# A change to a kernel

A Trainium2 kernel in raw Bass. Each change is traced through the code before it is run; then its result is given, and at the end why.

## The inputs

From the reference program:

~~~python
kernel_name = 'mk_seq_preln_d1_jaxref_r2_c3e78d'
~~~

The reference program's inputs, by name, type and shape:

~~~text
L0_attn_x: float32 [2, 8192, 512]
L0_attn_Wq: float32 [512, 512]
L0_attn_bq: float32 [512]
L0_attn_Wk: float32 [512, 512]
L0_attn_bk: float32 [512]
L0_attn_Wv: float32 [512, 512]
L0_attn_bv: float32 [512]
L0_attn_Wg1: float32 [512, 16]
L0_attn_bg1: float32 [16]
L0_attn_Wg2: float32 [16, 512]
L0_attn_bg2: float32 [512]
L0_ffn_router_w: float32 [64, 512]
L0_ffn_w_gate: float32 [64, 512, 384]
L0_ffn_w_up: float32 [64, 512, 384]
L0_ffn_w_down: float32 [64, 384, 512]
L0_ffn_ws_gate_up: float32 [512, 768]
L0_ffn_ws_down: float32 [384, 512]
~~~

## The kernel

This version passes the check below. Parts that the changes do not touch are left out, as marked.

~~~python
import math
from contextlib import ExitStack
import concourse.bass as bass
from concourse import mybir
ACT = mybir.ActivationFunctionType
ALU = mybir.AluOpType
AX = mybir.AxisListType
f32, f32r, bf16, i32 = mybir.dt.float32, mybir.dt.float32r, mybir.dt.bfloat16, mybir.dt.int32
P = 128
DIM = 512
KC = DIM // P
H, D = 16, 32
C = 64
HC = C // 2
# ... lines 15 to 20 left out
NCH = TB // C
NBLK = NTOK // TB
E, TOPK, CAP = 64, 8, 256
F = 384
# ... lines 25 to 29 left out
SCALE = 1.0 / math.sqrt(D)
# ... lines 31 to 33 left out
WPART = KC * F
WCOLS = 3 * WPART
PIECES = ([slice(i * WPART // 2, (i + 1) * WPART // 2) for i in range(4)]
          + [slice(2 * WPART + i * DIM, 2 * WPART + (i + 1) * DIM) for i in range(FC)])
# ... lines 38 to 44 left out
        self.sem, self.n, self.early = sem, n, early
# ... lines 46 to 49 left out
        self.pair, self.odd = pair, odd
    def value(self, event, k=None, back=0):
        k = event.n - 1 if k is None else k
        return self.pair * (2 * event.n) + event.after(self.odd - back, k)
# ... lines 54 to 58 left out
def layer_kernel(nc, x, Wq, bq, Wk, bk, Wv, bv, Wg1, bg1, Wg2, bg2, router_w, w_gate, w_up, w_down,
# ... lines 60 to 66 left out
    with nc.allow_non_contiguous_dma(reason="small weights and per-row pieces"):
# ... lines 68 to 72 left out
def phase_tokens(nc, x_rows, Wq, bq, Wk, bk, Wv, bv, Wg1, bg1, Wg2, bg2, router_w, ws_gate_up,
                 ws_down, out_rows, norm_rows, table_dram):
    ctx = ExitStack()
    with ctx:
        def sb(name, shape, dt=f32):
            return ctx.enter_context(nc.sbuf_tensor(name, shape, dt))
        def sem(name):
            return ctx.enter_context(nc.semaphore(name))
        ident = sb("ident", [P, P])
        causal = sb("causal", [P, C])
        decay_mask = sb("decay_mask", [P, P])
        seg_start = sb("seg_start", [P, TB])
        before = sb("before", [P, P], bf16)
# ... lines 86 to 124 left out
        S = sb("S", [P, KC, D])
        U = sb("U", [P, KC, D])
        R = sb("R", [P, NCH, KC, D])
        MX = [sb(f"MX{i}", [P, 8]) for i in range(2)]
        PR = [sb(f"PR{i}", [P, 8, C]) for i in range(2)]
        SU = [sb(f"SU{i}", [P, 8]) for i in range(2)]
        RU = [sb(f"RU{i}", [P, 8]) for i in range(2)]
        AM = [sb(f"AM{i}", [P, 4, P]) for i in range(2)]
        WT = [sb(f"WT{i}", [P, 4, P]) for i in range(2)]
# ... lines 134 to 138 left out
        rs2 = sb("rs2", [P, NT])
        XR = sb("XR", [P, NT, ROW])
        LT = sb("LT", [E, TB])
        LG = sb("LG", [P, NT, E])
        rmx = sb("rmx", [P, NT])
        PB = sb("PB", [P, NT, E])
        rsu = sb("rsu", [P, NT])
        rre = sb("rre", [P, NT])
        top = sb("top", [P, NT, 8])
        RP = sb("RP", [P, NT, E])
        M = sb("M", [P, NT, E], bf16)
        PW = sb("PW", [P, NT, E])
        PO = sb("PO", [P, NT, E])
        VA = sb("VA", [P, NT, E])
        T1 = sb("T1", [P, NT, E])
        T2 = sb("T2", [P, NT, E])
        carry = sb("carry", [P, E])
        key8 = sb("key8", [P, NT, 8])
        slot8 = sb("slot8", [P, NT, 8], i32)
        tokf = sb("tokf", [P, NT])
        toki = sb("toki", [P, NT], i32)
        TG = sb("TG", [P, TB])
        WG = sb("WG", [P, TB])
        HT = [sb(f"HT{i}", [P, FC, TB], f32r) for i in "hl"]
        bank = [ctx.enter_context(nc.psum_tensor(f"bank{i}", [P, 512], f32)) for i in range(GB)]
        sa = ctx.enter_context(nc.psum_tensor("sa", [P, 2, 512], f32))
        pt_bank = ctx.enter_context(nc.psum_tensor("pt_bank", [P, 512], f32))
        ot_bank = ctx.enter_context(nc.psum_tensor("ot_bank", [P, 512], f32))
        begun = sem("begun")
        consts_made = sem("consts_made")
        consts_done = sem("consts_done")
        gate_clear = sem("gate_clear")
        weights_in = sem("weights_in")
        table_clear = sem("table_clear")
        rw_turned = sem("rw_turned")
        rw_ready = sem("rw_ready")
        w_high = sem("w_high")
        w_low = sem("w_low")
        pool_chain = sem("pool_chain")
        pe_apart, dve_apart, pool_apart = (sem(f"{e}_apart") for e in ("pe", "dve", "pool"))
        primed = []
        def event(name, n=1):
            primed.append(Event(sem(name), n, n))
            return primed[-1]
        x_loaded = event("x_loaded", 16)
        rows_stored = event("rows_stored", 16)
        out_stored = event("out_stored", 16)
        scattered = Event(sem("scattered"), 16 * TOPK * NT, 0)
        slots_used = event("slots_used")
        var1_ready = event("var1_ready")
        rstd1_ready = event("rstd1_ready")
        shift1_ready = event("shift1_ready")
        xn_ready = event("xn_ready")
        xt_filled = event("xt_filled", 2)
        xh_ready = event("xh_ready", 2)
        xl_ready = event("xl_ready", 2)
        g1_filled = event("g1_filled")
        g1_tanh = event("g1_tanh", 2)
        s1_ready = event("s1_ready")
        g2_filled = event("g2_filled", 2)
        th_ready = event("th_ready", 4)
        al_ready = event("al_ready")
        q_filled = event("q_filled", 2)
        q_ready = event("q_ready", 4)
        k_filled = event("k_filled", 2)
        k_ready = event("k_ready", 4)
        fs_ready = event("fs_ready")
        inverted = event("inverted")
        qd_half = event("qd_half")
        kd_half = event("kd_half")
        qd_ready = event("qd_ready")
        kd_ready = event("kd_ready")
        v_filled = event("v_filled", 2)
        v_ready = event("v_ready", 2)
        ktok_filled = event("ktok_filled", 2)
        ktok_ready = event("ktok_ready", 2)
        dk_filled = event("dk_filled", 2)
        r_ready = event("r_ready", 4)
        dk_used = event("dk_used")
        a_first = event("a_first", 4)
        scored = event("scored", 4)
        a_masked = event("a_masked", 4)
        max_ready = event("max_ready", 4)
        exped = event("exped", 4)
        p_ready = event("p_ready", 4)
        pt_filled = event("pt_filled", 4)
        w_ready = event("w_ready", 4)
        o_first = event("o_first", 4)
        ot_filled = event("ot_filled", 4)
        ot_evac = event("ot_evac", 4)
        at_filled = event("at_filled", 2)
        x2_ready = event("x2_ready", 2)
        var2_ready = event("var2_ready", 2)
        rstd2_ready = event("rstd2_ready", 2)
        x2n_ready = event("x2n_ready", 2)
        x2t_filled = event("x2t_filled", 2)
        x2h_ready = event("x2h_ready", 2)
        x2l_ready = event("x2l_ready", 2)
        rl_filled = event("rl_filled")
        lt_ready = event("lt_ready")
        rlt_filled = event("rlt_filled")
        logits_shifted = event("logits_shifted")
        router_exped = event("router_exped")
        m_ready = event("m_ready")
        rows_ready = event("rows_ready")
        pos_filled = event("pos_filled")
        pos_used = event("pos_used")
        slots_ready = event("slots_ready")
        gu_filled = event("gu_filled", 3)
        gu_tanh = event("gu_tanh", 3)
        gu_ready = event("gu_ready", 3)
        hh_ready = event("hh_ready", 3)
        hl_ready = event("hl_ready", 3)
        dn_filled = event("dn_filled", 2)
        out_ready = event("out_ready", 2)
        dve_chain = sem("dve_chain")
        READ = {"DK": (dk_used, 0), "G1": (g1_tanh, 1),
                "Qa": (q_ready, 1), "Qb": (q_ready, 3), "G2a": (th_ready, 1), "G2b": (th_ready, 3),
                "Ka": (k_ready, 1), "Kb": (k_ready, 3), "ATr0": (x2_ready, 0), "ATr1": (x2_ready, 1),
                "V0": (v_ready, 0), "V1": (v_ready, 1), "KTok0": (ktok_ready, 0), "KTok1": (ktok_ready, 1),
                "X2Ta": (x2l_ready, 0), "X2Tb": (x2l_ready, 1), "RL": (lt_ready, 0),
                "RLT": (logits_shifted, 0), "GU0": (gu_ready, 0),
                "GU1": (gu_ready, 1), "GU2": (gu_ready, 2), "DN0": (out_ready, 0), "DN1": (out_ready, 1)}
        XT_BANK = (sa[:, 0, :], pt_bank[:, :])
        S_COLS, A_COLS = slice(0, 4 * C), slice(4 * C, 8 * C)
        POS_COLS = slice(2 * P, 2 * P + 3 * E)
        def bank_of(job):
            return bank[BANK_OF[job]]
        def pieces_of(w, chunks, width):
            return [w[:, 0:chunks, i:i + TB] for i in range(0, width, TB)]
        stages = [QT[0], QT[1], KT[0], KT[1], QD, KD, V, X2, KTok, AL, EX]
        staged = []
        for w, src, chunks, width in ((wq, Wq, KC, DIM), (wk, Wk, KC, DIM), (wv, Wv, KC, DIM),
                                      (wsgu, ws_gate_up, KC, 2 * F), (wsd, ws_down, FC, DIM)):
            rows = src.rearrange("(c p) n -> p c n", p=P)
            for i, (high, low) in enumerate(zip(pieces_of(w[0], chunks, width), pieces_of(w[1], chunks, width))):
                st = stages[len(staged)]
                st = (st[:, :, :].rearrange("p a b -> p (a b)")[:, 0:chunks * TB].rearrange("p (c n) -> p c n", c=chunks))
                staged.append((st, high, low, rows[:, :, i * TB:(i + 1) * TB]))
        wg1_f = XR[:, 1, 0:KC * GP].rearrange("p (c n) -> p c n", c=KC)
        rw = XR[0:E, 0, 0:DIM]
        staged.append((wg1_f, wg1[0][:, :, :], wg1[1][:, :, :], None))
        WEIGHT_DMAS = 8
        piece_in = [sem(f"piece_in{i}") for i in range(len(staged) - 1)]
        block = ctx.enter_context(nc.Block())
        @block.sync
        def _(sp):
            def load_x(t):
                sp.dma_start(X[t.buf][:, :, :], x_rows[t.pair * 2 + t.odd, :, :, :]).then_inc(x_loaded.sem, 16)
            sp.wait_ge(begun, 1)
            load_x(Turn(0, 0))
            for (dst, _, _, src), come in zip(staged[:-1], piece_in):
                sp.dma_start(dst, src).then_inc(come, 16)
            sp.wait_ge(gate_clear, 1)
            sp.dma_start(wg1_f[:, :, 0:GH], Wg1.rearrange("(c p) n -> p c n", p=P)).then_inc(weights_in, 16)
            sp.dma_start(wg2[0:GH, :], Wg2).then_inc(weights_in, 16)
            sp.dma_start(rw, router_w).then_inc(weights_in, 16)
            for dst, src in ((bq4, bq), (bk4, bk), (b2, bg2)):
# ... lines 297 to 322 left out
        def _(pool):
# ... lines 324 to 339 left out
            for h in range(2):
                link(nc.gpsimd.affine_select(out=causal[h * C:(h + 1) * C, :], in_=causal[h * C:(h + 1) * C, :],
                                             compare_op=ALU.is_ge, fill=NEG, base=0, pattern=[[-1, C]],
                                             channel_multiplier=1))
            link(nc.gpsimd.memset(decay_mask[:, :], math.sqrt(D)))
            for h in range(2):
                link(nc.gpsimd.affine_select(out=decay_mask[h * C:(h + 1) * C, :],
                                             in_=decay_mask[h * C:(h + 1) * C, :], compare_op=ALU.is_gt,
                                             fill=0.0, base=0, pattern=[[0, 2], [1, C]], channel_multiplier=-1))
# ... lines 349 to 357 left out
            link(nc.gpsimd.memset(seg_start[:, :].rearrange("p (s t) -> p s t", t=HC)[:, :, 0:1], 1.0))
# ... lines 359 to 371 left out
            def decayed_q(t):
# ... lines 373 to 379 left out
                first = QD[:, :, :].rearrange("p c (n s) -> p (c n) s", s=C)[:, :, 0:HC]
                r = AL[:, :, :].rearrange("p c (n s) -> p (c n) s", s=C)[:, :, HC - 1]
                nc.gpsimd.tensor_tensor(first, first, bc(r, HC), ALU.mult).then_inc(qd_ready.sem, 1)
            def decayed_k(t):
                pool.wait_ge(k_ready.sem, t.value(k_ready))
                pool.wait_ge(inverted.sem, t.value(inverted))
                pool.wait_ge(scored.sem, t.value(scored, back=1))
# ... lines 387 to 391 left out
                first = KD[:, :, :].rearrange("p c (n s) -> p (c n) s", s=C)[:, :, 0:HC]
                m = FS[t.buf][:, :, :, 0].rearrange("p c n -> p (c n)")
                nc.gpsimd.tensor_tensor(first, first, bc(m, HC), ALU.mult).then_inc(kd_ready.sem, 1)
# ... lines 395 to 420 left out
        def _(act):
# ... lines 422 to 454 left out
            def ktok_evac(t, k):
                act.wait_ge(ktok_filled.sem, t.value(ktok_filled, k))
                act.wait_ge(dk_filled.sem, t.value(dk_filled, back=1))
                nc.scalar.activation(KTok[:, k, :], bank_of(f"KTok{k}")[:, :], ACT.Copy,
                                     scale=math.sqrt(D)).then_inc(ktok_ready.sem, 1)
# ... lines 460 to 565 left out
        def _(pe):
            seen = []
            def take(job, t, jobs):
                at = jobs.index(job)
                mine = BANK_OF[job]
                prior = [j for j in jobs[:at] if BANK_OF[j] == mine]
# ... lines 572 to 579 left out
                owner = t if (name not in PROJECT or jobs is PROJECT) else t.next()
                pe.wait_ge(ev.sem, owner.value(ev, k, back=back))
                return bank_of(job)
            def split_product(out, stationary, moving, first=True, last=True):
                (sh, sl), (mh, ml) = stationary, moving
                nc.tensor.matmul(out, sh, mh, start=first, stop=False)
                nc.tensor.matmul(out, sh, ml, start=False, stop=False)
                return nc.tensor.matmul(out, sl, mh, start=False, stop=last)
            def both(pair, *at):
                return [p[at] for p in pair]
            ALL = slice(None)
            def xt(t, k):
                b = XT_BANK[k]
                pe.wait_ge(xn_ready.sem, t.value(xn_ready))
                for a in range(2):
                    for tile in range(NT):
                        last = nc.tensor.transpose(b[:, a * TB + tile * P:a * TB + (tile + 1) * P],
                                                   XN[:, tile, (2 * k + a) * P:(2 * k + a + 1) * P], ident[:, :])
                last.then_inc(xt_filled.sem, 1)
            def gate1(t, jobs=JOBS):
                b = take("G1", t, jobs)
                o = t if jobs is PROJECT else t.next()
                pe.wait_ge(xl_ready.sem, o.value(xl_ready))
                for c in range(KC):
                    last = split_product(b[0:GP, 0:TB], both(wg1, ALL, c, ALL), both(XT, ALL, c, ALL), c == 0, c == KC - 1)
                last.then_inc(g1_filled.sem, 1)
            def gate2(t, k, jobs=JOBS):
                b = take("G2a" if k == 0 else "G2b", t, jobs)
                o = t if jobs is PROJECT else t.next()
                pe.wait_ge(s1_ready.sem, o.value(s1_ready))
                for a in range(2):
                    m = 2 * k + a
                    last = nc.tensor.matmul(b[:, a * TB:(a + 1) * TB], wg2[:, m * P:(m + 1) * P], s1[:, :], start=True, stop=True)
                last.then_inc(g2_filled.sem, 1)
            def project(t, k, w, filled, names, jobs=JOBS, parts=(0, 1)):
                b = take(names[k], t, jobs) if 0 in parts else bank_of(names[k])
                for a in parts:
                    m = 2 * k + a
                    for c in range(KC):
                        last = split_product(b[:, a * TB:(a + 1) * TB], both(w, ALL, c, slice(m * P, (m + 1) * P)),
                                             both(XT, ALL, c, ALL), c == 0, c == KC - 1)
                if 1 in parts:
                    last.then_inc(filled.sem, 1)
            def values(t, tile, jobs=JOBS, chunks=range(KC)):
                b = take(f"V{tile}", t, jobs) if 0 in chunks else bank_of(f"V{tile}")
                for c in chunks:
                    last = split_product(b[:, :], both(XT, ALL, c, slice(tile * P, (tile + 1) * P)), both(wv, ALL, c, ALL),
                                         c == 0, c == KC - 1)
                if KC - 1 in chunks:
                    last.then_inc(v_filled.sem, 1)
            def ktok(t, tile, jobs=JOBS):
                b = take(f"KTok{tile}", t, jobs)
                o = t if jobs is PROJECT else t.next()
                pe.wait_ge(kd_ready.sem, o.value(kd_ready))
                for g in range(KC):
                    last = nc.tensor.transpose(b[:, g * P:(g + 1) * P], KD[:, g, tile * P:(tile + 1) * P], ident[:, :])
                last.then_inc(ktok_filled.sem, 1)
            def state_updates(t, odd, jobs=JOBS):
                o = t if jobs is PROJECT else t.next()
                pe.wait_ge(ktok_ready.sem, o.value(ktok_ready))
                pe.wait_ge(v_ready.sem, o.value(v_ready))
                if odd == 0:
                    b = take("DK", t, jobs)
                else:
                    b = bank_of("DK")
                    pe.wait_ge(dk_filled.sem, o.value(dk_filled, 0))
                apart(pe, pe_apart)
                rows = slice(C * odd, C * odd + C)
                for c in range(odd, NCH, 2):
                    for h in range(H):
                        g, r = divmod(h, 4)
                        col = (c * KC + g) * D
                        last = nc.tensor.matmul(b[D * r:D * r + D, col:col + D],
                                                KTok[rows, c // 2, h * D:(h + 1) * D],
                                                V[rows, c // 2, h * D:(h + 1) * D], start=True, stop=True)
                last.then_inc(dk_filled.sem, 1)
            def scores(t, u):
                tile, half = divmod(u, 2)
                q, k, qd, kd = QT[t.buf], KT[t.buf], QD, KD
                def inter(rs):
                    for gl in range(2):
                        for cc in range(2):
                            at = (2 * tile + cc) * C
                            for kh in range(2):
                                for r in rs:
                                    rows, g = slice(D * r, D * r + D), 2 * half + gl
                                    part = C * cc + HC * kh
                                    col = A_COLS.start + (2 * (r // 2) + gl) * C
                                    last = nc.tensor.matmul(sa[part:part + HC, r % 2, col + HC * kh:col + C],
                                                            kd[rows, g, at + HC * kh:at + HC * kh + HC],
                                                            qd[rows, g, at + HC * kh:at + C], start=True, stop=True)
                    return last
                def intra():
# ... lines 673 to 684 stand in the diff
                    pe.wait_ge(xl_ready.sem, t.next().value(xl_ready, 0))
                pe.wait_ge(a_masked.sem, t.value(a_masked, u - 1))
                apart(pe, pe_apart)
                inter((0, 1)).then_inc(a_first.sem, 1)
                intra()
                pe.wait_ge(a_first.sem, t.value(a_first, u))
                apart(pe, pe_apart)
                inter((2, 3)).then_inc(scored.sem, 1)
            def turn_probs(t, u):
                pe.wait_ge(p_ready.sem, t.value(p_ready, u))
                pe.wait_ge(w_ready.sem, t.value(w_ready, u - 1) if u else t.value(w_ready, back=1))
                if u == 0:
                    pe.wait_ge(xl_ready.sem, t.next().value(xl_ready, 1))
                for hp in range(4):
                    last = nc.tensor.transpose(pt_bank[:, hp * P:(hp + 1) * P],
                                               PR[u % 2][:, 2 * hp:2 * hp + 2, :].rearrange("p a b -> p (a b)"), ident[:, :])
                last.then_inc(pt_filled.sem, 1)
            def outputs(t, u):
                tile, half = divmod(u, 2)
                pe.wait_ge(w_ready.sem, t.value(w_ready, u))
                if u % 2 == 0:
                    pe.wait_ge(r_ready.sem, t.value(r_ready, 2 * tile + 1))
                pe.wait_ge(ot_evac.sem, t.value(ot_evac, u - 1))
                if u == 0:
                    pe.wait_ge(pos_used.sem, t.value(pos_used, back=1))
                apart(pe, pe_apart)
                def intra(cc):
                    rows = slice(C * cc, C * cc + C)
                    for gl in range(2):
                        for r in range(4):
                            h, pair = 4 * (2 * half + gl) + r, 2 * (r // 2) + gl
                            col = gl * P + C * cc
                            last = nc.tensor.matmul(ot_bank[D * r:D * r + D, col:col + C], V[rows, tile, h * D:(h + 1) * D],
                                                    WT[u % 2][rows, pair, C * (r % 2):C * (r % 2) + C],
                                                    start=(cc == 0 and gl == 0), stop=(cc == 1), skip_group_check=True)
                    return last
                intra(0).then_inc(o_first.sem, 1)
                for cc in range(2):
                    c = 2 * tile + cc
                    for gl in range(2):
                        g = 2 * half + gl
                        col = gl * P + C * cc
                        for r in range(4):
                            nc.tensor.matmul(ot_bank[D * r:D * r + D, col:col + C], R[D * r:D * r + D, c, g, :],
                                             QD[D * r:D * r + D, g, c * C:(c + 1) * C],
                                             start=False, stop=(cc == 0), skip_group_check=True)
                pe.wait_ge(o_first.sem, t.value(o_first, u))
                apart(pe, pe_apart)
                intra(1).then_inc(ot_filled.sem, 1)
            def turn_out(t, tile):
                b = take(f"ATr{tile}", t, JOBS)
                pe.wait_ge(ot_evac.sem, t.value(ot_evac, 2 * tile + 1))
                for g in range(KC):
                    last = nc.tensor.transpose(b[:, g * P:(g + 1) * P], OTs[tile][:, g, :], ident[:, :])
                last.then_inc(at_filled.sem, 1)
            def x2t(t, tile):
                pe.wait_ge(x2n_ready.sem, t.value(x2n_ready, tile))
                for k in range(2):
                    name = "X2Ta" if k == 0 else "X2Tb"
                    b = take(name, t, JOBS) if tile == 0 else bank_of(name)
                    for a in range(2):
                        last = nc.tensor.transpose(b[:, a * TB + tile * P:a * TB + (tile + 1) * P],
                                                   XR[:, tile, (2 * k + a) * P:(2 * k + a + 1) * P], ident[:, :])
                    if tile == NT - 1:
                        last.then_inc(x2t_filled.sem, 1)
            def router(t):
                b = take("RL", t, JOBS)
                for c in range(KC):
                    if c % 2 == 0:
                        pe.wait_ge(x2l_ready.sem, t.value(x2l_ready, c // 2))
                    last = split_product(b[0:E, 0:TB], both(rwT, ALL, c, ALL), both(XT, ALL, c, ALL), c == 0, c == KC - 1)
                last.then_inc(rl_filled.sem, 1)
            def turn_logits(t):
                b = take("RLT", t, JOBS)
                pe.wait_ge(lt_ready.sem, t.value(lt_ready))
                apart(pe, pe_apart)
                for tile in range(NT):
                    last = nc.tensor.transpose(b[:, tile * E:(tile + 1) * E], LT[:, tile * P:(tile + 1) * P], ident[0:E, 0:E])
                last.then_inc(rlt_filled.sem, 1)
            def positions(t):
                b = ot_bank[:, POS_COLS]
                pe.wait_ge(m_ready.sem, t.value(m_ready))
                pe.wait_ge(pos_used.sem, t.value(pos_used, back=1))
                pe.wait_ge(ot_evac.sem, t.value(ot_evac))
                nc.tensor.matmul(b[:, 0:E], before[:, :], M[:, 0, :], start=True, stop=True)
                nc.tensor.matmul(b[:, E:2 * E], ones_b[:, :], M[:, 0, :], start=True, stop=False)
                nc.tensor.matmul(b[:, E:2 * E], before[:, :], M[:, 1, :], start=False, stop=True)
                nc.tensor.matmul(b[:, 2 * E:3 * E], ones_b[:, :], M[:, 0, :], start=True, stop=False)
                nc.tensor.matmul(b[:, 2 * E:3 * E], ones_b[:, :], M[:, 1, :], start=False, stop=True).then_inc(pos_filled.sem, 1)
            def gate_up(t, m):
                b = take(f"GU{m}", t, JOBS)
                for a in range(2):
                    for c in range(KC):
                        last = split_product(b[:, a * TB:(a + 1) * TB],
                                             both(wsgu, ALL, c, slice(a * F + m * P, a * F + (m + 1) * P)),
                                             both(XT, ALL, c, ALL), c == 0, c == KC - 1)
                last.then_inc(gu_filled.sem, 1)
            def down(t, tile, parts=range(FC)):
                b = take(f"DN{tile}", t, JOBS) if 0 in parts else bank_of(f"DN{tile}")
                for m in parts:
                    pe.wait_ge(hl_ready.sem, t.value(hl_ready, m))
                    last = split_product(b[:, :], both(HT, ALL, m, slice(tile * P, (tile + 1) * P)), both(wsd, ALL, m, ALL),
                                         m == 0, m == FC - 1)
                if FC - 1 in parts:
                    last.then_inc(dn_filled.sem, 1)
            pe.wait_ge(consts_made, 1)
            pe.wait_ge(consts_done, 1)
            pe.wait_ge(weights_in, 16 * WEIGHT_DMAS)
            for c in range(KC):
                last = nc.tensor.transpose(bank[0][:, c * E:(c + 1) * E], rw[:, c * P:(c + 1) * P], ident[0:E, 0:E])
            last.then_inc(rw_turned, 1)
            pe.wait_ge(rw_ready, 4)
            pe.wait_ge(w_low, len(staged) + 1)
# ... lines 798 to 869 left out
        def _(dve):
# ... lines 871 to 880 left out
            def mid(ap, n):
                return ap.unsqueeze(1).to_broadcast([ap.shape[0], n, ap.shape[1]])
            def segs(ap):
                return ap.rearrange("p c (s t) -> p (c s) t", t=HC)
            def norm1(t):
                dve.wait_ge(x_loaded.sem, t.value(x_loaded))
                for k in range(NT):
                    ins = v.bn_stats(st1[:, k, :], X[t.buf][:, k, :])
                link(ins)
                apart(dve, dve_apart)
                for k in range(NT):
                    ins = v.bn_aggr(mv1[:, k, :], st1[:, k, :])
                link(ins)
                v.tensor_scalar(ve1[:, :], mv1[:, :, 1], EPS, None, ALU.add).then_inc(var1_ready.sem, 1)
            def shift1(t):
                dve.wait_ge(rstd1_ready.sem, t.value(rstd1_ready))
                dve.wait_ge(xn_ready.sem, t.value(xn_ready, back=1))
                v.scalar_tensor_tensor(sh1[:, :], mv1[:, :, 0], -1.0, rs1[:, :], ALU.mult, ALU.mult).then_inc(shift1_ready.sem, 1)
            def silu1(t):
                dve.wait_ge(g1_tanh.sem, t.value(g1_tanh))
                dve.wait_ge(g2_filled.sem, t.value(g2_filled, back=1))
                v.scalar_tensor_tensor(s1[:, :], t1[:, :], 1.0, z1[:, :], ALU.add, ALU.mult).then_inc(s1_ready.sem, 1)
            def decays(t):
                dve.wait_ge(al_ready.sem, t.value(al_ready))
                dve.wait_ge(qd_ready.sem, t.value(qd_ready, back=1))
                v.memset(segs(EX[:, :, :])[:, :, 0:1], 0.0)
                link(v.tensor_copy(segs(EX[:, :, :])[:, :, 1:HC], segs(AL[:, :, :])[:, :, 0:HC - 1]))
                for m in range(KC):
                    ins = v.tensor_tensor_scan(EX[:, m, :], EX[:, m, :], seg_start[:, :], 0.0, ALU.mult, ALU.add)
                link(ins)
                link(v.tensor_tensor(AL[:, :, :], EX[:, :, :], AL[:, :, :], ALU.mult))
            def products(t):
                v.tensor_copy(FS[t.buf][:, :, :, :].rearrange("p c n a -> p (c n a)"),
                              segs(AL[:, :, :])[:, :, HC - 1]).then_inc(fs_ready.sem, 1)
                dve.wait_ge(fs_ready.sem, t.value(fs_ready))
            def inverse(t, m):
                ins = v.reciprocal(AL[:, m, :], AL[:, m, :])
                if m == KC - 1:
                    ins.then_inc(inverted.sem, 1)
                else:
                    link(ins)
            def values(t, k):
                dve.wait_ge(v_filled.sem, t.value(v_filled, k))
                if k == 0:
                    dve.wait_ge(ot_filled.sem, t.value(ot_filled, back=1))
                    dve.wait_ge(dk_filled.sem, t.value(dk_filled, back=1))
                v.tensor_tensor(V[:, k, :], bank_of(f"V{k}")[:, :], bvb[:, :], ALU.add).then_inc(v_ready.sem, 1)
            def state(t, chunks):
                dve.wait_ge(dk_filled.sem, t.value(dk_filled))
                dve.wait_ge(ot_filled.sem, t.value(ot_filled, back=1))
                for c in chunks:
                    mid_f, end_f = FS[t.buf][:, :, c, 0], FS[t.buf][:, :, c, 1]
                    if c == 0:
                        ins = v.scalar_tensor_tensor(R[:, c, :, :], S[:, :, :], keep[:, bass.ds(t.pair * 2 + t.odd, 1)],
                                                     bc(mid_f, D), ALU.mult, ALU.mult)
                    else:
                        ins = v.tensor_tensor(R[:, c, :, :], S[:, :, :], bc(mid_f, D), ALU.mult)
                    ins.then_inc(r_ready.sem, 1)
                    dve.wait_ge(r_ready.sem, t.value(r_ready, c))
                    dk = bank_of("DK")[:, c * P:(c + 1) * P].rearrange("p (g e) -> p g e", g=KC)
                    ins = v.tensor_tensor(U[:, :, :], R[:, c, :, :], dk, ALU.add)
                    if c == NCH - 1:
                        ins.then_inc(dk_used.sem, 1)
                        dve.wait_ge(dk_used.sem, t.value(dk_used))
                    else:
                        link(ins)
                    link(v.tensor_tensor(S[:, :, :], U[:, :, :], bc(end_f, D), ALU.mult))
            def softmax_a(t, u):
                b = u % 2
                dve.wait_ge(scored.sem, t.value(scored, u))
                if u >= 2:
                    dve.wait_ge(pt_filled.sem, t.value(pt_filled, u - 2))
                else:
                    dve.wait_ge(pt_filled.sem, t.value(pt_filled, back=1))
                mask = causal[:, :].unsqueeze(1).unsqueeze(1).to_broadcast([P, 2, 4, C])
                link(v.tensor_tensor(PR[b][:, :, :].rearrange("p (x n) k -> p x n k", x=2),
                                     sa[:, :, S_COLS].rearrange("p x (n k) -> p x n k", k=C), mask, ALU.add))
                v.tensor_reduce(MX[b][:, :], PR[b][:, :, :], AX.X, ALU.max, negate=True).then_inc(max_ready.sem, 1)
                later = decay_mask[:, 0:C].unsqueeze(1).unsqueeze(1).to_broadcast([P, 2, 4, C])
                v.tensor_tensor(AM[b][:, :, :].rearrange("p n (x k) -> p x n k", x=2),
                                sa[:, :, A_COLS].rearrange("p x (n k) -> p x n k", k=C), later,
                                ALU.mult).then_inc(a_masked.sem, 1)
            def softmax_b(t, u):
                b = u % 2
                dve.wait_ge(exped.sem, t.value(exped, u))
                link(v.reciprocal(RU[b][:, :], SU[b][:, :]))
                v.tensor_tensor(PR[b][:, :, :], PR[b][:, :, :], bc(RU[b][:, :], C), ALU.mult).then_inc(p_ready.sem, 1)
            def weights(t, u):
                dve.wait_ge(pt_filled.sem, t.value(pt_filled, u))
                dve.wait_ge(a_masked.sem, t.value(a_masked, u))
                if u >= 2:
                    dve.wait_ge(ot_filled.sem, t.value(ot_filled, u - 2))
                else:
                    dve.wait_ge(ot_filled.sem, t.value(ot_filled, back=1))
                v.tensor_tensor(WT[u % 2][:, :, :], pt_bank[:, :].rearrange("p (n k) -> p n k", k=P), AM[u % 2][:, :, :],
                                ALU.add).then_inc(w_ready.sem, 1)
            def residual(t, k):
                dve.wait_ge(at_filled.sem, t.value(at_filled, k))
                if k == 0:
                    dve.wait_ge(out_stored.sem, t.value(out_stored, back=1))
                v.tensor_tensor(X2[:, k, :], bank_of(f"ATr{k}")[:, :], X[t.buf][:, k, :], ALU.add).then_inc(x2_ready.sem, 1)
                dve.wait_ge(x2_ready.sem, t.value(x2_ready, k))
                link(v.bn_stats(st2[:, k, :], X2[:, k, :]))
                apart(dve, dve_apart)
                link(v.bn_aggr(mv2[:, k, :], st2[:, k, :]))
                v.tensor_scalar(ve2[:, k:k + 1], mv2[:, k, 1:2], EPS, None, ALU.add).then_inc(var2_ready.sem, 1)
            def norm2(t, k):
                dve.wait_ge(rstd2_ready.sem, t.value(rstd2_ready, k))
                if k == 0:
                    dve.wait_ge(rows_stored.sem, t.value(rows_stored, back=1))
                    dve.wait_ge(x2t_filled.sem, t.value(x2t_filled, back=1))
                v.tensor_scalar(XR[:, k, 0:DIM], X2[:, k, :], mv2[:, k, 0:1], rs2[:, k:k + 1],
                                ALU.subtract, ALU.mult).then_inc(x2n_ready.sem, 1)
            def route_a(t):
                dve.wait_ge(rlt_filled.sem, t.value(rlt_filled))
                lg = bank_of("RLT")[:, 0:NT * E].rearrange("p (a b) -> p a b", a=NT)
                link(v.tensor_reduce(rmx[:, :], lg, AX.X, ALU.max))
                v.tensor_tensor(LG[:, :, :], lg, bc(rmx[:, :], E), ALU.subtract).then_inc(logits_shifted.sem, 1)
            def route_b(t):
                dve.wait_ge(router_exped.sem, t.value(router_exped))
                link(v.tensor_reduce(rsu[:, :], PB[:, :, :], AX.X, ALU.add))
                link(v.reciprocal(rre[:, :], rsu[:, :]))
                link(v.tensor_tensor(PB[:, :, :], PB[:, :, :], bc(rre[:, :], E), ALU.mult))
                apart(dve, dve_apart)
                for k in range(NT):
                    ins = v.max(top[:, k, :], PB[:, k, :])
                link(ins)
                apart(dve, dve_apart)
                for k in range(NT):
                    ins = v.match_replace(RP[:, k, :], top[:, k, :], PB[:, k, :], -1.0)
                link(ins)
                dve.wait_ge(pos_filled.sem, t.value(pos_filled, back=1))
                v.tensor_tensor(M[:, :, :], RP[:, :, :], PB[:, :, :], ALU.is_lt).then_inc(m_ready.sem, 1)
                dve.wait_ge(m_ready.sem, t.value(m_ready))
                link(v.tensor_tensor(PW[:, :, :], PB[:, :, :], M[:, :, :], ALU.mult))
                link(v.tensor_reduce(rsu[:, :], PW[:, :, :], AX.X, ALU.add))
                link(v.reciprocal(rre[:, :], rsu[:, :]))
                v.tensor_tensor(XR[:, :, DIM:ROW], PW[:, :, :], bc(rre[:, :], E), ALU.mult).then_inc(rows_ready.sem, 1)
            def route_c(t):
                dve.wait_ge(pos_filled.sem, t.value(pos_filled))
                b = ot_bank[:, POS_COLS]
                link(v.tensor_tensor(PO[:, :, :], b[:, 0:NT * E].rearrange("p (a b) -> p a b", a=NT), mid(carry[:, :], NT), ALU.add))
                v.tensor_tensor(carry[:, :], carry[:, :], b[:, NT * E:(NT + 1) * E], ALU.add).then_inc(pos_used.sem, 1)
                v.scalar_tensor_tensor(VA[:, :, :], PO[:, :, :], float(CAP), M[:, :, :], ALU.is_lt, ALU.mult)
                link(v.tensor_scalar(T1[:, :, :], PO[:, :, :], float(P), float(P * P - 1), ALU.is_ge, ALU.mult))
                link(v.scalar_tensor_tensor(T2[:, :, :], PO[:, :, :], float(P), T1[:, :, :], ALU.mult, ALU.subtract))
                link(v.tensor_tensor(T1[:, :, :], T2[:, :, :], mid(slot_base[:, :], NT), ALU.add))
                link(v.tensor_scalar(T2[:, :, :], T1[:, :, :], -1.0, float(NOWHERE), ALU.mult, ALU.add))
                link(v.tensor_tensor(T1[:, :, :], T2[:, :, :], VA[:, :, :], ALU.mult))
                apart(dve, dve_apart)
                for k in range(NT):
                    ins = v.max(key8[:, k, :], T1[:, k, :])
                link(ins)
                dve.wait_ge(slots_used.sem, t.value(slots_used, back=1))
                v.tensor_copy(toki[:, :], tokf[:, :])
                v.tensor_scalar(slot8[:, :, :], key8[:, :, :], -1.0, float(NOWHERE), ALU.mult, ALU.add).then_inc(slots_ready.sem, 1)
                dve.wait_ge(slots_ready.sem, t.value(slots_ready))
                link(v.tensor_scalar(tokf[:, :], tokf[:, :], float(TB), None, ALU.add))
            def low_part(filled, ready, t, k, source):
                dve.wait_ge(filled.sem, t.value(filled, k))
                half = slice(2 * k, 2 * k + 2)
                v.tensor_tensor(XT[1][:, half, :], source.rearrange("p (a b) -> p a b", a=2),
                                XT[0][:, half, :].bitcast(f32), ALU.subtract).then_inc(ready.sem, 1)
# ... lines 1044 to 1064 left out
            v.memset(sa[:, :, :], 0.0)
# ... lines 1066 to 1085 left out
            products(t)
# ... lines 1087 to 1094 left out
            with dve.Fori(0, NBLK // 2) as pair:
                for odd in range(2):
# ... lines 1097 to 1109 left out
                    products(n)
# ... lines 1111 to 1143 left out
def phase_experts(nc, w_gate, w_up, w_down, out_flat, norm_dram, table_dram):
    ctx = ExitStack()
    with ctx:
        def sb(name, shape, dt=f32):
            return ctx.enter_context(nc.sbuf_tensor(name, shape, dt))
        def sem(name):
            return ctx.enter_context(nc.semaphore(name))
# ... lines 1151 to 1167 left out
        bank = [ctx.enter_context(nc.psum_tensor(f"ebank{i}", [P, 512], f32)) for i in range(7)]
        TURN, HID, DOWN = (0, 1), (2, 3, 4), (5, 6)
        primed = []
        def event(name, n=1):
            primed.append(Event(sem(name), n, n))
            return primed[-1]
# ... lines 1174 to 1307 left out
        def _(pe):
# ... lines 1309 to 1317 left out
            with pe.Fori(0, E // 2) as pair:
                for odd in range(2):
# ... lines 1320 to 1322 left out
                    for m in range(FC):
                        pe.wait_ge(hf_ready.sem, t.value(hf_ready, m, back=1))
                        for a in range(2):
                            for c in range(KC):
                                at = a * WPART + c * F + m * P
                                high, low = WH[odd][:, at:at + P], WL[odd][:, at:at + P]
# ... lines 1329 to 1334 left out
                    for m, k in ((0, 0), (1, 0), (0, 1), (1, 1), (2, 0), (2, 1)):
# ... lines 1336 to 1339 left out
                        at = 2 * WPART + m * DIM
                        high, low = HH[:, m, k * P:(k + 1) * P], HL[:, m, k * P:(k + 1) * P]
                        for i, (h, w) in enumerate(((high, WH), (high, WL), (low, WH))):
                            last = nc.tensor.matmul(bank[DOWN[k]][:, :], h, w[odd][:, at:at + DIM],
# ... lines 1344 to 1347 left out
        def _(dve):
# ... lines 1349 to 1364 left out
            def xl(t):
                for k in range(ST):
                    dve.wait_ge(xh_ready.sem, t.value(xh_ready, k))
                    part = slice(k * P, (k + 1) * P)
                    v.tensor_tensor(XL[t.buf][:, :, part], bank[TURN[k]][:, :].rearrange("p (c s) -> p c s", c=KC),
                                    XH[t.buf][:, :, part].bitcast(f32), ALU.subtract).then_inc(xl_ready.sem, 1)
# ... lines 1371 to 1423 left out
~~~

## The check

Each version is built for the chip and then run in the instruction-level simulator with its race detector on. The run must end, and the outputs must be finite and agree with the reference within bounds. A version can fail by a data race, a semaphore race, a deadlock, NaN or inf, wrong values, a read of memory that it has not written, or a refusal by the build. The simulator fills memory that was never written with NaN and refuses most reads of bytes that still belong to an earlier tile.

## Change 1, to the kernel above

~~~diff
--- before.py
+++ after.py
@@ -673,12 +673,14 @@
                     for gl in range(2):
                         for cc in range(2):
                             at = (2 * tile + cc) * C
-                            for r in range(4):
-                                rows, g = slice(D * r, D * r + D), 2 * half + gl
-                                part = C * (r % 2)
-                                col = S_COLS.start + (2 * gl + cc) * C
-                                nc.tensor.matmul(sa[part:part + C, r // 2, col:col + C], q[rows, g, at:at + C],
-                                                 k[rows, g, at:at + C], start=True, stop=True)
+                            col = S_COLS.start + (2 * gl + cc) * C
+                            for qh in range(2):
+                                for r in range(4):
+                                    rows, g = slice(D * r, D * r + D), 2 * half + gl
+                                    part = C * (r % 2) + HC * qh
+                                    nc.tensor.matmul(sa[part:part + HC, r // 2, col:col + HC * (qh + 1)],
+                                                     q[rows, g, at + HC * qh:at + HC * qh + HC],
+                                                     k[rows, g, at:at + HC * (qh + 1)], start=True, stop=True)
                 if u == 0:
                     pe.wait_ge(qd_ready.sem, t.value(qd_ready))
                     pe.wait_ge(kd_ready.sem, t.value(kd_ready))
~~~

### Trace

1. The single hunk alters `intra()` inside `scores(t, u)`.
   - Before: for each `gl`, `cc`, `r`, one matmul of 64 queries by 64 keys went into `sa[C*(r%2):+64, r//2, col:col+64]`.
   - After: a loop `qh` in 0, 1 splits the queries. Each matmul has 32 stationary columns, output partitions `C*(r%2)+HC*qh`, and 32 keys for `qh=0` or 64 for `qh=1`.
   - Buffers touched: both banks of `sa` in `S_COLS`, `QT`, `KT`. No semaphore or wait is altered.

2. Shapes and operands. With C=64, HC=32, D=32, `rows` is one 32-partition strip for both operands, so the contraction is 32.
   - r=0, qh=0: the output is 32 by 32 at partition 0, bank 0. Stationary `q` has 32 columns and moving `k` has 32.
   - r=3, qh=1: the output starts at partition 96, bank 1, with 32 stationary and 64 moving columns.
   - For gl=1, cc=1, `col` is 3*64=192, and the last column written is 255, inside `S_COLS` 0..255. Every start partition is 0, 32, 64 or 96. Shapes and bounds are legal.

3. Does the missing upper-right square lose wanted data? For qh=0 the keys 32..63 of that chunk are no longer written. The mask starts from `causal`, whose `affine_select` fills NEG where key exceeds query. Queries 0..31 against keys 32..63 are all masked. For qh=1 all 64 keys are written. No wanted score is lost.

4. What does `softmax_a` read in the square left out? It adds `mask` to all of `sa[:, :, S_COLS]`.
   - Bank 0 is also `XT_BANK[0]`. `xt(t, 0)` writes columns 0..511 with transposes of `XN`, which are finite. Columns 32..63 at partitions 0..31 hold those values.
   - Bank 1 has `v.memset(sa[:, :, :], 0.0)` before the loop, and nothing printed writes its squares later.
   - The bytes are therefore written and finite. NEG's value is among the lines left out, but a normalised input is of ordinary size next to a mask constant. Nothing printed here yields NaN or wrong values.

5. Do the start flags damage other groups? Every matmul in `intra` and `inter` has `start=True, stop=True`, so none relies on accumulation. The has-written bits cleared over a bank and quadrant do not matter. This question closes on the flags.

6. PSUM ownership inside `intra`. The list of row strip, bank, quadrants is:
   - r=0: strip 0, bank 0, quadrants 0 and 1.
   - r=1: strip 1, bank 0, quadrants 2 and 3.
   - r=2: strip 2, bank 1, quadrants 0 and 1.
   - r=3: strip 3, bank 1, quadrants 2 and 3.
   
   No bank and quadrant is written from two row strips within `intra`, before or after the change. The function is clean on its own.

7. The neighbours on the same queue are:
   - `inter((0, 1)).then_inc(a_first.sem, 1)`
   - `intra()`
   - `pe.wait_ge(a_first.sem, t.value(a_first, u))`, `apart(pe, pe_apart)`
   - `inter((2, 3)).then_inc(scored.sem, 1)`
   
   `inter` writes `sa[part:part + HC, r % 2, ...]` with `part = C*cc + HC*kh`. So strip 0 reaches bank 0 in all four quadrants, and strip 1 reaches bank 1 in all four. Each of these is a 32-row by 32-column tile.

8. Can `inter((0, 1))` and `intra()` overlap on one bank and quadrant? The last four inter matmuls (gl=1, cc=1) are:
   - kh=0: strip 0 to bank 0 quadrant 2, then strip 1 to bank 1 quadrant 2.
   - kh=1: strip 0 to bank 0 quadrant 3, then strip 1 to bank 1 quadrant 3.
   
   The new intra begins:
   - qh=0: strip 0 to bank 0 q0; strip 1 to bank 0 q2; strip 2 to bank 1 q0; strip 3 to bank 1 q2.
   - qh=1: strip 1 to bank 0 q3 and strip 3 to bank 1 q3, among others.
   
   So strip 1 meets strip 0's bank 0 q2 and q3. Strip 3 meets strip 1's bank 1 q2 and q3. The columns differ (S against A), but the Trainium skill's PSUM page says two TensorE writes from different row tiles of one tiling mode into one bank and quadrant raise a collision, and that software must synchronise them.

9. The earlier code had the same bank and quadrant overlap. What differed? Its intra tiles had 64 output partitions against a 32-row contraction, a 32 by 64 tile. The inter tiles are 32 by 32, so the two groups were of different tiling modes. The skill's measured collision is worded for "one tiling mode". The skill does not state what happens across a change of mode.

10. `outputs` shows the same discipline.
    - `intra(0)` uses 64-row tiles at strip 0, and the `R` matmuls use 32-row tiles into the same `ot_bank` quadrants with no wait between.
    - Only `intra(1)`, the same mode as `intra(0)` at the other row half, gets `pe.wait_ge(o_first.sem, ...)`.
    - `state_updates` likewise waits on `dk_filled` between its two row halves.
    
    In `scores`, `a_first` separates the two equal-mode `inter` groups. The waits guard same-mode row-tile changes.

11. With the new intra in 32 by 32 mode, is there a closing line between `inter((0, 1))` and `intra()`? The `a_masked` wait and the first `apart` stand before `inter((0, 1))`. The `a_first` wait stands after `intra()`. Nothing printed stands between. Matmuls keep program order, but the tensor page shows tiles in different strips running concurrently, about 4 ns apart in start, so queue order is no separation.

12. The other border: intra strip 0 (bank 0 q0, q1) against `inter((2, 3))` strip 2 (bank 0, all quadrants). The `a_first` wait concerns only `inter((0, 1))`; no increment hangs on intra's last matmul. The body of `apart` is left out, so that border stays uncertain.

13. Semaphore counts: `a_first` and `scored` still rise once per call, four per turn. The returned `last` of intra is unused by any printed increment. No deadlock or semaphore race arises.

14. Ranking: values, bounds and counts hold. The fault met first is the same-mode row-tile pair in one `sa` bank and quadrant, inter strip 0 against intra strip 1, on the first `scores` call and every later one. The forecast is a PSUM bank conflict reported as a data race. The remaining doubt is whether the detector treats mode as read here.

Verdict before the run: it fails with a data race (chance of passing: 24 in 100).

### Result

The version failed with a data race.

~~~text
PsumBankConflict: PSUM bank conflict (core 0): PE WRITE(sa) and the earlier PE WRITE(sa) both use PSUM bank 4, partitions 64-95, and nothing orders them: the earlier instruction is PE instruction #241 and engine PE is only synchronized with PE instructions through #224. PSUM collision: two Tensor Engine matmuls from different row tiles (stationary operands at SBUF partitions 0 and 32, tiling mode 32x32) write the same PSUM bank quadrant (partitions 64-95 and 64-95) without ordering. The PE array runs different row tiles of one tiling mode concurrently; on trn2 this is NRT error 1004 (PSUM_COLLISION) at 4 or more fp32 columns per matmul and silently wrong sums at 1-2 columns.
Prior Instruction I-1159 :  PE Matmult out=[dt.float32@sa_set+65856:[[1024, 32], [1, 64]]] in=[dt.float32@QD_set+320:[[1024, 32], [1, 64]], dt.float32@KD_set+320:[[1024, 32], [1, 32]]] start_tensor_calc=True stop_tensor_calc=True tile_size=(32, 32) tile_position=(0, 64) 
Current Instruction I-1164 :  PE Matmult out=[dt.float32@sa_set+65536:[[1024, 32], [1, 32]]] in=[dt.float32@KT0_set+32768:[[1024, 32], [1, 32]], dt.float32@QT0_set+32768:[[1024, 32], [1, 32]]] start_tensor_calc=True stop_tensor_calc=True tile_size=(32, 32) tile_position=(32, 64) 
~~~

## Trying a fix

Steps 8 and 11 found it: I-1159 is `inter((0, 1))` at row position 0, I-1164 the new `intra()` at row position 32, both 32x32 in bank 4, partitions 64-95. Step 12's border before `inter((2, 3))` has the same gap, so both need a fence.

~~~diff
--- before.py
+++ after.py
@@ -216,5 +216,5 @@
         r_ready = event("r_ready", 4)
         dk_used = event("dk_used")
-        a_first = event("a_first", 4)
+        a_first = event("a_first", 8)
         scored = event("scored", 4)
         a_masked = event("a_masked", 4)
@@ -679,7 +679,8 @@
                                     rows, g = slice(D * r, D * r + D), 2 * half + gl
                                     part = C * (r % 2) + HC * qh
-                                    nc.tensor.matmul(sa[part:part + HC, r // 2, col:col + HC * (qh + 1)],
-                                                     q[rows, g, at + HC * qh:at + HC * qh + HC],
-                                                     k[rows, g, at:at + HC * (qh + 1)], start=True, stop=True)
+                                    last = nc.tensor.matmul(sa[part:part + HC, r // 2, col:col + HC * (qh + 1)],
+                                                            q[rows, g, at + HC * qh:at + HC * qh + HC],
+                                                            k[rows, g, at:at + HC * (qh + 1)], start=True, stop=True)
+                    return last
                 if u == 0:
                     pe.wait_ge(qd_ready.sem, t.value(qd_ready))
@@ -689,6 +690,8 @@
                 apart(pe, pe_apart)
                 inter((0, 1)).then_inc(a_first.sem, 1)
-                intra()
-                pe.wait_ge(a_first.sem, t.value(a_first, u))
+                pe.wait_ge(a_first.sem, t.value(a_first, 2 * u))
+                apart(pe, pe_apart)
+                intra().then_inc(a_first.sem, 1)
+                pe.wait_ge(a_first.sem, t.value(a_first, 2 * u + 1))
                 apart(pe, pe_apart)
                 inter((2, 3)).then_inc(scored.sem, 1)
~~~

Each of the three groups now completes before the next starts, and inside each group no bank and quadrant sees two row strips. `a_first` rises eight times a turn, matching indices 2u and 2u+1 for u 0 to 3, so no wait should starve. The remaining risk is in left-out lines: how events are primed, whether `a_first` is used there, and what `apart` counts. The skipped square stays written and masked, so a pass is expected. Chance of passing: 88 in 100.

The patched version passed the check.

The pass confirms that the two fences, with `a_first` counting eight, meet the check, though the patched version was not run on a chip. The patch cures the fault and keeps the query split. It gives up the overlap of `intra()` with both `inter` groups. No run tested the second fence alone. The forecast's doubts about priming and `apart` rested on left-out lines.

## Why change 1 failed

The deciding rule is on the Trainium skill's PSUM page: different row tiles of one tiling mode must not write one bank and quadrant unordered. The kernel before the change had the same overlap, but its `intra()` outputs had 64 partitions, so the modes differed. A chip would be harmed: the `inter` and new `intra()` writes have 32 or 64 columns, and the page measures error 1004 at 4 or more.

The trace in hindsight. The forecast was right. Steps 8, 9 and 11 decided it: the shared bank and quadrant, the change to one mode, and no wait between. One statement is false, without effect on the verdict: step 13 speaks of the returned `last` of `intra()` in `scores`, but that function assigns no `last` and returns nothing, before or after the change. Step 8's list is incomplete: strip 2 also meets strip 1 in bank 1, quadrants 0 and 1. The result settles step 14's doubt about whether the detector reads the mode.

Step 12's second border, `intra()` before `inter((2, 3))`, is likely a fault too, since nothing printed waits for `intra()` there. No run reached it alone, and the judgement leans on the left-out body of `apart`. The patched version raises `a_first` on the last matmul of `intra()` and waits for it before `inter((2, 3))`. Step 4 leans on the unseen value of NEG.

To carry over. When a matmul's output or contraction is split smaller, recompute its tile size, then compare row tile, bank and quadrant with neighbouring PE matmuls that now share its tiling mode. Check that a completion wait or an explicit drain stands between any two of one tiling mode from different row tiles that write one bank and quadrant.
